# A change to a kernel

A Trainium2 kernel in Tile for eight cores. Each change is traced through the code before it is run; then its result is given, and at the end why.

## The inputs

From the reference program:

~~~python
kernel_name = 'mk_conv_attn_hybrid_d2_conv_nchw512_r2_e1adaa'
~~~

The reference program's inputs, by name, type and shape, before any split over the cores:

~~~text
x: bfloat16 [4, 256, 32, 32]
L0_conv_wk: bfloat16 [128, 256]
L0_conv_bk: bfloat16 [128]
L0_conv_wv: bfloat16 [128, 256]
L0_conv_bv: bfloat16 [128]
L0_conv_wq: bfloat16 [128, 256]
L0_conv_bq: bfloat16 [128]
L0_conv_wwg: bfloat16 [128, 128]
L0_conv_bn1_g: bfloat16 [128]
L0_conv_bn1_b: bfloat16 [128]
L0_conv_bn1_m: bfloat16 [128]
L0_conv_bn1_v: bfloat16 [128]
L0_conv_wout: bfloat16 [256, 128]
L0_conv_bout: bfloat16 [256]
L0_conv_bn2_g: bfloat16 [256]
L0_conv_bn2_b: bfloat16 [256]
L0_conv_bn2_m: bfloat16 [256]
L0_conv_bn2_v: bfloat16 [256]
L1_attn_w_qkv: bfloat16 [256, 768]
L1_attn_w_out: bfloat16 [256, 256]
L1_attn_b_out: bfloat16 [256]
L1_ffn_Wr: bfloat16 [256, 8]
L1_ffn_W1: bfloat16 [8, 256, 1024]
L1_ffn_b1: bfloat16 [8, 1024]
L1_ffn_W2: bfloat16 [8, 1024, 256]
L1_ffn_b2: bfloat16 [8, 256]
~~~

## The kernel

This version passes the check below.

~~~python
import numpy as np
import ml_dtypes
import concourse.bass as bass
from concourse import mybir
from concourse.kernels.custom_comms.operand import get_peer_info
from concourse.libnrt import PhysicalAddress, logical_to_physical_core_id
BF = mybir.dt.bfloat16
F32 = mybir.dt.float32
F32R = mybir.dt.float32r
I32 = mybir.dt.int32
I16 = mybir.dt.int16
U32 = mybir.dt.uint32
AF = mybir.ActivationFunctionType
ALU = mybir.AluOpType
AX = mybir.AxisListType
ET = mybir.EngineType
def input_shard_spec():
    return {"x": (("core_a", "core_b"), None, None, None)}
def kernel(tc, ins, outs):
    nc = tc.nc
    out = outs[0]
    mm = nc.tensor.matmul
    V_, A_, G_ = nc.vector, nc.scalar, nc.gpsimd
    cst = np.zeros((128, 532), dtype=np.float32)
    cst[:, 0:128] = np.eye(128)
    cst[:, 128:256] = np.triu(np.ones((128, 128)), 1)
    cst[:, 256:384] = np.eye(128) - 1.0 / 256.0
    cst[:, 384:512] = -1.0 / 256.0
    cst[:, 512:520] = 1.0 / 256.0
    cst[:, 520:528] = np.arange(8)[None, :]
    cst[:, 528:532] = np.kron(np.eye(4), np.ones((32, 1)))
    cst_d = nc.inline_tensor(cst.astype(ml_dtypes.bfloat16), name="cst_table")
    with (
        tc.sbuf_pool(name="cp", bufs=1) as cp,
        tc.sbuf_pool(name="wp", bufs=1) as wp,
        tc.psum_pool(name="pp", bufs=1) as psum,
        tc.manual_schedule(engines={ET.PE, ET.DVE, ET.Activation, ET.Pool}),
    ):
        names = iter(range(10 ** 6))
        def bank(b, shape=(128, 512), dtype=F32):
            return psum.tile(list(shape), dtype, name=f"b{b}_{next(names)}", offset=2048 * b)
        xf = ins["x"][0].rearrange("(g p) h w -> p g (h w)", p=128)
        xb = cp.tile([128, 2, 1024], BF, name="xb")
        cstt = cp.tile([128, 532], BF, name="cstt")
        wkvq = cp.tile([128, 3, 256], BF, name="wkvq")
        pra = cp.tile([2, 128], BF, name="pra")
        bkr = cp.tile([1, 128], BF, name="bkr")
        prb = cp.tile([16, 128], BF, name="prb")
        prc = cp.tile([80, 128], BF, name="prc")
        wout = cp.tile([128, 2, 128], BF, name="wout")
        wwg = cp.tile([128, 128], BF, name="wwg")
        wqkv = cp.tile([128, 2, 768], BF, name="wqkv")
        awo = cp.tile([128, 2, 256], BF, name="awo")
        wr = cp.tile([128, 2, 8], BF, name="wr")
        def row(k, n=1):
            return ins[k][:].rearrange("(g p) -> g p", g=n)
        nc.sync.dma_start(out=wkvq[:, 2], in_=ins["L0_conv_wq"][:, :])
        nc.scalar.dma_start(out=cstt[:, 0:128], in_=cst_d[:, 0:128])
        G_.dma_start(out=pra[1:2, :], in_=row("L0_conv_bq"))
        nc.sync.dma_start(out=xb[:, :, 0:512], in_=xf[:, :, 0:512])
        nc.scalar.dma_start(out=xb[:, :, 512:1024], in_=xf[:, :, 512:1024])
        G_.dma_start(out=wkvq[:, 1], in_=ins["L0_conv_wv"][:, :])
        nc.scalar.dma_start(out=wqkv[:], in_=ins["L1_attn_w_qkv"][:, :].rearrange("(g p) f -> p g f", p=128))
        nc.sync.dma_start(out=pra[0:1, :], in_=row("L0_conv_bv"))
        G_.dma_start(out=wkvq[:, 0], in_=ins["L0_conv_wk"][:, :])
        nc.sync.dma_start(out=bkr[:], in_=row("L0_conv_bk"))
        G_.dma_start(out=cstt[:, 128:532], in_=cst_d[:, 128:532])
        rows = {"bn1_v": (3, 1), "bn2_v": (12, 2), "bn1_g": (0, 1), "bn2_g": (6, 2), "bn1_b": (1, 1), "bn1_m": (2, 1),
                "bout": (4, 2), "bn2_b": (8, 2), "bn2_m": (10, 2)}
        for k, (r, n) in rows.items():
            eng = G_ if k in ("bn1_b", "bn1_m", "bout") else nc.sync
            eng.dma_start(out=prb[r:r + n, :], in_=row("L0_conv_" + k, n))
        nc.sync.dma_start(out=prb[14:16, :], in_=row("L1_attn_b_out", 2))
        nc.sync.dma_start(out=wout[:], in_=ins["L0_conv_wout"][:, :].rearrange("(g p) c -> p g c", p=128))
        G_.dma_start(out=wwg[:], in_=ins["L0_conv_wwg"][:, :])
        nc.sync.dma_start(out=wr[:], in_=ins["L1_ffn_Wr"][:, :].rearrange("(g p) f -> p g f", p=128))
        nc.sync.dma_start(out=prc[0:64, :], in_=ins["L1_ffn_b1"][:, :].rearrange("e (m p) -> (e m) p", p=128))
        nc.sync.dma_start(out=awo[:], in_=ins["L1_attn_w_out"][:, :].rearrange("(g p) f -> p g f", p=128))
        nc.sync.dma_start(out=prc[64:80, :], in_=ins["L1_ffn_b2"][:, :].rearrange("e (c p) -> (e c) p", p=128))
        A_.preload_act_table_set("natural_log_exp_and_others")
        ident = cstt[:, 0:128]
        tri = cstt[:, 128:256]
        cen = cstt[:, 256:384]
        neg = cstt[:, 384:512]
        inv256 = cstt[:, 512:513]
        iota8 = cstt[:, 520:528]
        heads = cstt[:, 528:532]
        iota2 = cp.tile([128, 1024], I16, name="iota2")
        G_.iota(iota2[:], [[2, 1024]], base=0, channel_multiplier=0, allow_small_or_imprecise_dtypes=True)
        hb_pool = G_.partition_id() % 2
        onesb = cp.tile([128, 128], BF, name="onesb")
        V_.memset(onesb[:], 1.0)
        xg = [cp.tile([128, 1536], BF, name=f"xg{k}") for k in range(2)]
        for k in range(2):
            V_.memset(xg[k][:, 1024:1536], 0.0)
        hb_dve = V_.partition_id() % 2
        eps5 = cp.tile([128, 1], F32, name="eps5")
        V_.memset(eps5[:], 1e-5)
        ln16 = cp.tile([128, 1], F32, name="ln16")
        V_.memset(ln16[:], -float(np.log(16.0)))
        yes = [cp.tile([128, 2, 512], BF, name=f"ye{i}") for i in range(2)]
        for y_ in yes:
            V_.memset(y_[:], 0.0)
        W1 = wp.tile([128, 8, 2, 1024], BF, name="W1")
        W2 = wp.tile([128, 8, 8, 256], BF, name="W2")
        every = [[wp.tile([128, 8, 256], BF, name=f"every{c}{h}") for h in range(2)] for c in range(2)]
        tb = cp.tile([128, 2, 1024], BF, name="tb")
        tbo = cp.tile([128, 2, 512], BF, name="tbo")
        wc = cp.tile([128, 2, 768], BF, name="wc")
        wrc = cp.tile([128, 2, 2, 8], BF, name="wrc")
        prf = cp.tile([128, 96], F32, name="prf")
        bvq = cp.tile([128, 2], F32, name="bvq")
        QT = cp.tile([128, 2, 512], BF, name="QT")
        KT = cp.tile([128, 2, 1024], BF, name="KT")
        KTs = cp.tile([128, 256], BF, name="KTs")
        Vt = cp.tile([128, 8, 256], BF, name="Vt")
        OT = cp.tile([128, 2, 512], BF, name="OT")
        t2 = [cp.tile([128, 512], BF, name=f"t2{c}") for c in range(2)]
        sq2 = [cp.tile([128, 512], BF, name=f"sq2{c}") for c in range(2)]
        with (
            tc.sbuf_pool(name="s1p", bufs=1) as sp,
            tc.sbuf_pool(name="s1e", bufs=8) as ep,
            tc.sbuf_pool(name="atp", bufs=14) as ap_,
            tc.sbuf_pool(name="ato", bufs=1) as ao_,
        ):
            psw = bank(7)
            for i in range(8):
                mm(psw[:], lhsT=onesb[:], rhs=xg[0][:, 1024:1536], start=True, stop=True)
            identr = sp.tile([128, 128], F32R, name="identr")
            G_.tensor_copy(identr[:], ident)
            wT = sp.tile([128, 3, 256], BF, name="wT")
            def wtrans(i, b):
                pt = bank(b, (128, 256), BF)
                for g in range(2):
                    nc.tensor.transpose(pt[:, g * 128:(g + 1) * 128], wkvq[:, i, g * 128:(g + 1) * 128], ident)
                V_.tensor_copy(wT[:, i], pt[:])
            vr = sp.tile([128, 1024], F32R, name="vr")
            qr = sp.tile([128, 1024], F32R, name="qr")
            def proj(i, s, b):
                pq = bank(b)
                for g in range(2):
                    mm(pq[:], lhsT=wT[:, i, g * 128:(g + 1) * 128], rhs=xb[:, g, s * 512:(s + 1) * 512], start=(g == 0), stop=(g == 1))
                return pq
            wtrans(2, 6)
            psb = bank(4, (128, 2), BF)
            nc.tensor.transpose(psb[:], pra[:], ident[0:2, 0:2])
            V_.tensor_copy(bvq[:], psb[:])
            wtrans(1, 7)
            pq0 = proj(2, 0, 0)
            A_.activation(qr[:, 0:512], pq0[:], AF.Identity, bias=bvq[:, 1:2])
            pq1 = proj(2, 1, 1)
            V_.tensor_scalar(qr[:, 512:1024], pq1[:], bvq[:, 1:2], None, op0=ALU.add)
            pv0 = proj(1, 0, 2)
            A_.activation(vr[:, 0:512], pv0[:], AF.Identity, bias=bvq[:, 0:1])
            wtrans(0, 5)
            pv1 = proj(1, 1, 3)
            A_.activation(vr[:, 512:1024], pv1[:], AF.Identity, bias=bvq[:, 0:1])
            kT = sp.tile([128, 8, 128], F32, name="kT")
            Sb = [4, 0, 2]
            Es, rzs = {}, {}
            Ss = {}
            def smm(nb):
                S = Ss[nb] = bank(Sb[nb % 3], (128, 1024))
                for s in range(2):
                    sl = slice(s * 512, s * 512 + 512)
                    mm(S[:, sl], lhsT=vr[:, nb * 128:(nb + 1) * 128], rhs=qr[:, sl], start=True, stop=True)
            def sexp(nb):
                nm = ep.tile([128, 1], F32, name="nm")
                V_.tensor_reduce(nm[:], Ss[nb][:], axis=AX.X, op=ALU.max, negate=True)
                E = ap_.tile([128, 1024], BF, tag="P", name="E")
                Z = ep.tile([128, 1], F32, name="Z")
                A_.activation(E[:], Ss[nb][:], AF.Exp, bias=nm[:], accum_out=Z[:])
                Es[nb] = (E, Z)
            def norm1(nb, eng=G_):
                rz = ep.tile([128, 1], F32, name="rz")
                V_.reciprocal(rz[:], Es[nb][1][:])
                ks = ep.tile([128, 128], BF, name="ks")
                eng.tensor_scalar(ks[:], kT[:, nb], rz[:], None, op0=ALU.mult)
                rzs[nb] = ks
            pks = {}
            def kproj(hf):
                pk = pks[hf] = bank(6 + hf, (128, 4, 128))
                mm(pk[:], lhsT=onesb[0:1, :], rhs=bkr[:].unsqueeze(1).to_broadcast([1, 4, 128]), start=True, stop=False)
                for j in range(4):
                    nb = hf * 4 + j
                    for g in range(2):
                        mm(pk[:, j], lhsT=xb[:, g, nb * 128:(nb + 1) * 128], rhs=wT[:, 0, g * 128:(g + 1) * 128], start=False, stop=(j == 3 and g == 1))
            def kcopy(hf):
                A_.copy(kT[:, hf * 4:hf * 4 + 4].rearrange("p a b -> p (a b)"), pks[hf][:].rearrange("p a b -> p (a b)"))
            def av1(nb):
                for s in range(2):
                    mm(pav[s][:], lhsT=rzs[nb][:], rhs=Es[nb][0][:, s * 512:(s + 1) * 512], start=(nb == 0), stop=(nb == 7))
            sv = cp.tile([128, 3], F32, name="sv")
            s1 = cp.tile([128, 1], F32, name="s1")
            s2 = cp.tile([128, 2], F32, name="s2")
            u = cp.tile([128, 1], F32, name="u")
            ub = cp.tile([128, 1], BF, name="ub")
            wos = sp.tile([128, 2, 128], BF, name="wos")
            wosT = sp.tile([128, 256], BF, name="wosT")
            woT = sp.tile([128, 256], BF, name="woT")
            wcmb = sp.tile([128, 256], BF, name="wcmb")
            bet0 = sp.tile([128, 2], F32, name="bet0")
            beta = sp.tile([128, 2], F32, name="beta")
            def prep1a():
                pp = bank(6, (128, 16), BF)
                nc.tensor.transpose(pp[:], prb[:], ident[0:16, 0:16])
                V_.tensor_copy(prf[:, 0:16], pp[:])
                G_.tensor_copy(sv[:, 0:1], prf[:, 3:4])
                G_.tensor_copy(sv[:, 1:3], prf[:, 12:14])
            def wload():
                G_.tensor_copy(W1[:, :, 0, 0:1], prf[:, 0:8].unsqueeze(2))
                G_.tensor_copy(W2[:, :, 0, 0:1], prf[:, 0:8].unsqueeze(2))
                for e in range(8):
                    nc.sync.dma_start(out=W1[:, e], in_=ins["L1_ffn_W1"][e].rearrange("(k p) h -> p k h", p=128))
                    nc.sync.dma_start(out=W2[:, e], in_=ins["L1_ffn_W2"][e].rearrange("(m p) c -> p m c", p=128))
            def prep1b():
                A_.activation(sv[:], sv[:], AF.Ln, bias=eps5[:])
                A_.activation(sv[:], sv[:], AF.Exp, scale=-0.5)
            def prep1c():
                V_.tensor_mul(s2[:], sv[:, 1:3], prf[:, 6:8])
                V_.tensor_mul(s1[:], sv[:, 0:1], prf[:, 0:1])
            def prep1d(g):
                G_.tensor_scalar(wos[:, g], wout[:, g], s2[:, g:g + 1], None, op0=ALU.mult)
            def prep1e():
                G_.tensor_mul(u[:], prf[:, 2:3], s1[:])
                G_.tensor_sub(ub[:], prf[:, 1:2], u[:])
                G_.tensor_sub(bet0[:], prf[:, 4:6], prf[:, 10:12])
                G_.tensor_mul(bet0[:], bet0[:], s2[:])
                G_.tensor_add(bet0[:], bet0[:], prf[:, 8:10])
            def centre(g, b, o, w, pt=None, q=0):
                pt = pt or bank(b)
                for k in range(2):
                    mm(pt[:, q:q + w], lhsT=(cen if k == g else neg), rhs=wqkv[:, k, o:o + w], start=(k == 0), stop=(k == 1))
                return pt
            smm(0)
            smm(1)
            pcv = bank(7)
            for g in range(2):
                centre(g, 7, 512, 256, pcv, g * 256)
            smm(2)
            kproj(0)
            A_.copy(wc[:, :, 512:768], pcv[:].rearrange("p (g f) -> p g f", g=2))
            sexp(0)
            kcopy(0)
            kproj(1)
            sexp(1)
            kcopy(1)
            smm(3)
            norm1(0)
            sexp(2)
            prep1a()
            pav = [bank(6), bank(7)]
            smm(4)
            av1(0)
            norm1(1)
            sexp(3)
            prep1b()
            smm(5)
            av1(1)
            norm1(2)
            wload()
            sexp(4)
            prep1c()
            smm(6)
            av1(2)
            norm1(3)
            prep1d(0)
            sexp(5)
            smm(7)
            av1(3)
            norm1(4)
            prep1d(1)
            sexp(6)
            av1(4)
            norm1(5)
            prep1e()
            sexp(7)
            po = {}
            def residual(s):
                for g in range(2):
                    po[s, g] = bank(2 * s + g)
                    mm(po[s, g][:], lhsT=ident, rhs=xb[:, g, s * 512:(s + 1) * 512], start=True, stop=False)
            residual(1)
            av1(5)
            pp = bank(4, (128, 256), BF)
            for g in range(2):
                nc.tensor.transpose(pp[:, g * 128:(g + 1) * 128], wos[:, g], ident)
            norm1(6, V_)
            V_.tensor_scalar(woT[:], pp[:], s1[:], None, op0=ALU.mult)
            V_.tensor_copy(wosT[:], pp[:])
            pc = bank(5)
            mm(pc[:, 0:256], lhsT=wwg[:], rhs=woT[:], start=True, stop=True)
            for g in range(2):
                mm(pc[:, 256 + g:257 + g], lhsT=wosT[:, g * 128:(g + 1) * 128], rhs=ub[:], start=True, stop=True)
            norm1(7, V_)
            V_.tensor_copy(wcmb[:], pc[:, 0:256])
            av1(6)
            residual(0)
            av1(7)
            V_.tensor_add(beta[:], pc[:, 256:258], bet0[:])
            c0 = centre(0, 4, 0, 512)
            av = [sp.tile([128, 512], BF, name=f"av{s}") for s in range(2)]
            A_.copy(av[0][:], pav[0][:])
            V_.tensor_copy(av[1][:], pav[1][:])
            sq = sp.tile([128, 2, 1024], BF, name="sq")
            for s in range(2):
                for g in range(2):
                    mm(po[s, g][:], lhsT=wcmb[:, g * 128:(g + 1) * 128], rhs=av[s][:], start=False, stop=True)
            A_.copy(wc[:, 0, 0:512], c0[:])
            c1 = centre(1, 5, 0, 512)
            h0, h1 = slice(0, 512), slice(512, 1024)
            A_.activation(tb[:, 0, h0], po[0, 0][:], AF.Relu, bias=beta[:, 0:1])
            V_.tensor_scalar(tb[:, 1, h0], po[0, 1][:], beta[:, 1:2], 0.0, op0=ALU.add, op1=ALU.max)
            A_.activation(tb[:, 0, h1], po[1, 0][:], AF.Relu, bias=beta[:, 0:1])
            A_.activation(tb[:, 1, h1], po[1, 1][:], AF.Relu, bias=beta[:, 1:2])
            V_.tensor_mul(sq[:, :, h0], tb[:, :, h0], tb[:, :, h0])
            G_.tensor_copy(tbo[:], tb[:, :, bass.ds(hb_pool * 512, 512)])
            V_.tensor_mul(sq[:, :, h1], tb[:, :, h1], tb[:, :, h1])
            A_.copy(wc[:, 1, 0:512], c1[:])
            st = [bank(0, (128, 8)), bank(1, (128, 8))]
            rt = sp.tile([128, 8], F32, name="rt")
            rtr = sp.tile([128, 8], F32R, name="rtr")
            rtf = rtr[:].bitcast(F32)
            m2 = sp.tile([128, 8], F32, name="m2")
            def stats(i, src, s):
                for b in range(4 * s, 4 * s + 4):
                    for k in range(2):
                        mm(st[i][:, b:b + 1], lhsT=src[:, k, b * 128:(b + 1) * 128], rhs=inv256, start=(k == 0), stop=(k == 1))
            def kproj2(g, s, b):
                pk = bank(b)
                for k in range(2):
                    mm(pk[:], lhsT=wc[:, k, 256 + g * 128:256 + (g + 1) * 128], rhs=tb[:, k, s * 512:(s + 1) * 512], start=(k == 0), stop=(k == 1))
                return pk
            def qproj(g, b):
                pq = bank(b)
                for k in range(2):
                    mm(pq[:], lhsT=wc[:, k, g * 128:(g + 1) * 128], rhs=tbo[:, k], start=(k == 0), stop=(k == 1))
                return pq
            stats(0, tb, 0)
            stats(1, sq, 0)
            stats(0, tb, 1)
            stats(1, sq, 1)
            A_.activation(m2[:], st[0][:], AF.Square)
            V_.tensor_sub(rt[:], st[1][:], m2[:])
            V_.tensor_scalar(rt[:], rt[:], 0.0, None, op0=ALU.max)
            Ku = sp.tile([128, 1024], F32, name="Ku")
            Ku1 = sp.tile([128, 1024], F32, name="Ku1")
            Qu = sp.tile([128, 2, 512], F32, name="Qu")
            A_.activation(rt[:], rt[:], AF.Ln, bias=eps5[:])
            A_.activation(rtr[:], rt[:], AF.Exp, scale=-0.5)
            rt16 = cp.tile([128, 2], F32, name="rt16")
            A_.activation(rt16[:], rt[:, 0:2], AF.Exp, scale=-0.5, bias=ln16[:])
            pq0 = qproj(0, 4)
            V_.tensor_copy(Qu[:, 0], pq0[:])
            rto = sp.tile([128, 4], F32R, name="rto")
            V_.tensor_copy(rto[:], rtr[:, bass.ds(hb_dve * 4, 4)])
            pk0 = [kproj2(0, 0, 6), None]
            A_.copy(KT[:, 0, 0:256], pk0[0][:, 0:256])
            A_.copy(Ku[:, 256:512], pk0[0][:, 256:512])
            def qscale(b):
                qrep = bank(b)
                for b in range(4):
                    mm(qrep[:, b * 128:(b + 1) * 128], lhsT=rto[:, b:b + 1].to_broadcast([128, 128]), rhs=identr[:], start=True, stop=True)
                return qrep
            pk0[1] = kproj2(0, 1, 7)
            A_.copy(Ku[:, 512:1024], pk0[1][:])
            qrep = qscale(1)
            pk1 = [kproj2(1, 0, 0), None]
            A_.copy(Ku1[:, 0:512], pk1[0][:])
            V_.tensor_mul(QT[:, 0], Qu[:, 0], qrep[:])
            def krep(b):
                rep_ = bank(b, (128, 1024))
                for b in range(8):
                    mm(rep_[:, b * 128:(b + 1) * 128], lhsT=rtr[:, b:b + 1].to_broadcast([128, 128]), rhs=identr[:], start=True, stop=True)
                return rep_
            krs = []
            def k0scale():
                krs.append(krep(6))
                V_.tensor_mul(KT[:, 0, 256:1024], Ku[:, 256:1024], krs[0][:, 256:1024])
            def q1():
                pq = qproj(1, 1)
                V_.tensor_copy(Qu[:, 1], pq[:])
                qrep = qscale(0)
                V_.tensor_mul(QT[:, 1], Qu[:, 1], qrep[:])
            def prep5(b):
                pp = bank(b, (128, 80), BF)
                nc.tensor.transpose(pp[:], prc[:], ident[0:80, 0:80])
                V_.tensor_copy(prf[:, 16:96], pp[:])
            def prep6(b):
                pc = bank(b, (128, 16))
                for g in range(2):
                    for k in range(2):
                        mm(pc[:, g * 8:8 + g * 8], lhsT=(cen if k == g else neg), rhs=wr[:, k], start=(k == 0), stop=(k == 1))
                pcv = pc[:].rearrange("p (g e) -> p g e", g=2)
                V_.tensor_copy(wrc[:, :, 0], pcv)
                V_.tensor_tensor(wrc[:, :, 1], pcv, wrc[:, :, 0], op=ALU.subtract)
            def kg1():
                pk1[1] = kproj2(1, 1, 1)
                V_.tensor_copy(Ku1[:, 512:1024], pk1[1][:])
            def k1scale():
                V_.tensor_mul(KT[:, 1], Ku1[:], krs[0][:])
                V_.tensor_mul(KTs[:], KT[:, 0, 0:256], krs[0][:, 0:256])
            def vstep(v, b):
                pv = bank(b, (128, 2, 256))
                for j in range(2):
                    for k in range(2):
                        mm(pv[:, j], lhsT=tb[:, k, (2 * v + j) * 128:(2 * v + j + 1) * 128], rhs=wc[:, k, 512:768], start=(k == 0), stop=(k == 1))
                V_.tensor_tensor(Vt[:, 2 * v:2 * v + 2], pv[:], rtf[:, 2 * v:2 * v + 2].unsqueeze(2).to_broadcast([128, 2, 256]), op=ALU.mult)
            for c in range(2):
                for h in range(2):
                    G_.memset(every[c][h][:, 1:8], 0.0)
            its = [(g, jb) for g in range(2) for jb in range(8)]
            Ps, acc = {}, {}
            slots = iter([4, 2] * 3 + [4, 6, 2] * 20)
            def scores(it):
                g, jb = it
                for pr in range(2):
                    S = bank(next(slots), (128, 2, 512))
                    for j in range(2):
                        h = pr * 2 + j
                        mm(S[:, j], lhsT=KT[32 * h:32 * h + 32, g, jb * 128:(jb + 1) * 128], rhs=QT[32 * h:32 * h + 32, g], start=True, stop=True)
                    P = ap_.tile([128, 2, 512], BF, tag="P", name="P")
                    A_.activation(P[:], S[:], AF.Exp, scale=(rt16[:, jb:jb + 1] if it in its[:2] else 1.0 / 16.0))
                    Ps[it, pr] = P
            def avs(it, prs=(0, 1)):
                g, jb = it
                if jb == 0 and 0 in prs:
                    acc[g] = [bank(0), bank(1)]
                a = acc[g]
                hh = [h for pr in prs for h in (2 * pr, 2 * pr + 1)]
                for h in hh:
                    mm(a[1][32 * h:32 * h + 32], lhsT=onesb[:, 0:32], rhs=Ps[it, h // 2][:, h % 2], start=(jb == 0), stop=(jb == 7), tile_position=(0, 32 * h))
                for h in hh:
                    mm(a[0][32 * h:32 * h + 32], lhsT=Vt[:, jb, g * 128 + 32 * h:g * 128 + 32 * h + 32], rhs=Ps[it, h // 2][:, h % 2], start=(jb == 0), stop=(jb == 7), tile_position=(0, 32 * h))
                if jb < 7 and prs[-1] == 1:
                    for t in a:
                        mm(t[:], lhsT=xg[0][:, 1024:1152], rhs=xg[0][:, 1024:1536], start=False, stop=False)
            rd = [ao_.tile([128, 512], F32, name=f"rd{g}") for g in range(2)]
            nu = ao_.tile([128, 512], F32, name="nu")
            dn = ao_.tile([128, 512], F32, name="dn")
            LIMIT = 60.0
            bnd = ao_.tile([128, 2, 2], F32, name="bnd")
            bprod = ao_.tile([128, 2], F32, name="bprod")
            bprb = ao_.tile([128, 2], BF, name="bprb")
            bmax = ao_.tile([1, 1], F32, name="bmax")
            flag = ao_.tile([1, 1], I32, name="flag")
            def bound_a():
                G_.tensor_copy(KT[:, 0, 0:256], KTs[:])
                for i, t, n in ((0, QT, 512), (1, KT, 1024)):
                    src, w = sq[:, :, 0:n], n
                    V_.tensor_scalar(src.bitcast(I16), t[:].bitcast(I16), 0x7FFF, None, op0=ALU.bitwise_and)
                    while w > 128:
                        w //= 2
                        V_.tensor_max(src[:, :, 0:w], src[:, :, 0:w], src[:, :, w:2 * w])
                    V_.tensor_reduce(bnd[:, i], src[:, :, 0:w], axis=AX.X, op=ALU.max)
                V_.tensor_mul(bprod[:], bnd[:, 0], bnd[:, 1])
                V_.tensor_copy(bprb[:], bprod[:])
            def bound_b():
                pb = bank(next(slots), (1, 8))
                for g in range(2):
                    mm(pb[:, 4 * g:4 * g + 4], lhsT=bprb[:, g:g + 1], rhs=heads, start=True, stop=True)
                V_.tensor_reduce(bmax[:], pb[:], axis=AX.X, op=ALU.max)
                V_.tensor_scalar(flag[:], bmax[:], 16.0 * LIMIT, None, op0=ALU.is_gt)
            def norm_g0():
                V_.tensor_copy(dn[:], acc[0][1][:])
                V_.tensor_copy(nu[:], acc[0][0][:])
                V_.reciprocal(rd[0][:], dn[:])
                V_.tensor_mul(OT[:, 0], nu[:], rd[0][:])
            def exact_attention():
                QTf = QT[:].rearrange("p g n -> p (g n)")
                KTf = KT[:].rearrange("p g n -> p (g n)")
                OTf = OT[:].rearrange("p g n -> p (g n)")
                with tc.For_i(0, 8, 1) as it:
                    g = it // 4
                    po_ = bank(by, (128, 128))
                    xq = ao_.tile([128, 128], BF, name="xq")
                    xk = ap_.tile([128, 1024], BF, tag="P", name="xk")
                    xv = ap_.tile([128, 8, 128], BF, tag="P", name="xv")
                    V_.tensor_copy(xq[:], QTf[:, bass.ds(it * 128, 128)])
                    V_.tensor_copy(xk[:], KTf[:, bass.ds(g * 1024, 1024)])
                    V_.tensor_copy(xv[:], Vt[:, :, bass.ds(g * 128, 128)])
                    for h in range(4):
                        hp = slice(32 * h, 32 * h + 32)
                        S = bank(bx, (128, 1024))
                        for s in range(2):
                            mm(S[:, s * 512:(s + 1) * 512], lhsT=xq[hp, :], rhs=xk[hp, s * 512:(s + 1) * 512], start=True, stop=True)
                        nm = ao_.tile([128, 1], F32, name="xnm")
                        V_.tensor_reduce(nm[:], S[:], axis=AX.X, op=ALU.max, negate=True)
                        V_.tensor_scalar(nm[:], nm[:], 1.0 / 16.0, None, op0=ALU.mult)
                        E = ap_.tile([128, 1024], BF, tag="P", name="xE")
                        Z = ao_.tile([128, 1], F32, name="xZ")
                        A_.activation(E[:], S[:], AF.Exp, scale=1.0 / 16.0, bias=nm[:], accum_out=Z[:])
                        V_.reciprocal(Z[:], Z[:])
                        V_.tensor_scalar(E[:], E[:], Z[:], None, op0=ALU.mult)
                        pt = bank(by + 1, (128, 8, 128), BF)
                        for j in range(8):
                            nc.tensor.transpose(pt[:, j], E[:, j * 128:(j + 1) * 128], ident)
                        EtT = ap_.tile([128, 8, 128], BF, tag="P", name="xT")
                        V_.tensor_copy(EtT[:], pt[:])
                        for j in range(8):
                            mm(po_[hp], lhsT=xv[:, j, 32 * h:32 * h + 32], rhs=EtT[:, j], start=(j == 0), stop=(j == 7), tile_position=(0, 32 * h))
                    V_.tensor_copy(OTf[:, bass.ds(it * 128, 128)], po_[:])
            scores(its[0])
            k0scale()
            vstep(0, 0)
            scores(its[1])
            kg1()
            k1scale()
            scores(its[2])
            vstep(1, 0)
            vstep(2, 1)
            scores(its[3])
            vstep(3, 0)
            scores(its[4])
            q1()
            prep5(1)
            prep6(0)
            pend = its[:5]
            def drain(n):
                while len(pend) > n:
                    p = pend.pop(0)
                    avs(p)
                    if p == (0, 7):
                        norm_g0()
            for i, it in enumerate(its[5:], 5):
                drain(max(4 - max(i - 6, 0), 2))
                scores(it)
                pend.append(it)
                if i == 5:
                    bound_a()
                if i == 8:
                    bound_b()
            drain(2)
            _, (fl,) = nc.values_load_multi_w_load_instructions(
                flag[0:1, :], engines=[ET.PE, ET.Activation, ET.DVE, ET.Pool, ET.SP], min_val=0, max_val=1, skip_runtime_bounds_check_because="a comparison gives 0 or 1")
            b0 = next(slots)
            po2 = [bank(b0), bank(b0 + 1)]
            bx, by = [b for b in (2, 4, 6) if b != b0]
            def outproj_a():
                for c in range(2):
                    mm(po2[c][:], lhsT=ident, rhs=tbo[:, c], start=True, stop=False)
                    mm(po2[c][:], lhsT=awo[:, 0, c * 128:(c + 1) * 128], rhs=OT[:, 0], start=False, stop=False)
            def outproj_b(s):
                sl = slice(s * 256, s * 256 + 256)
                for c in range(2):
                    mm(po2[c][:, sl], lhsT=awo[:, 1, c * 128:(c + 1) * 128], rhs=OT[:, 1, sl], start=False, stop=(s == 1))
            with tc.If(fl) as cmp:
                avs(its[-2])
                avs(its[-1])
                exact_attention()
                outproj_a()
                for s in range(2):
                    outproj_b(s)
            with cmp.Else():
                avs(its[-2])
                outproj_a()
                avs(its[-1], (0,))
                avs(its[-1], (1,))
                A_.activation(rd[1][:], acc[1][1][:], AF.Ln)
                for s in range(2):
                    sl = slice(s * 256, s * 256 + 256)
                    A_.activation(rd[1][:, sl], rd[1][:, sl], AF.Exp, scale=-1.0)
                    V_.tensor_mul(OT[:, 1, sl], acc[1][0][:, sl], rd[1][:, sl])
                    outproj_b(s)
            A_.activation(t2[0][:], po2[0][:], AF.Identity, bias=prf[:, 14:15])
            V_.tensor_scalar(t2[1][:], po2[1][:], prf[:, 15:16], None, op0=ALU.add)
            A_.activation(sq2[0][:], t2[0][:], AF.Square)
            V_.tensor_mul(sq2[1][:], t2[1][:], t2[1][:])
        with tc.sbuf_pool(name="qp", bufs=1) as qp, tc.sbuf_pool(name="l2p", bufs=1) as lp:
            z2t = [qp.tile([128, 256], BF, name=f"z2t{c}") for c in range(4)]
            Pd = [qp.tile([128, 1024], BF, name=f"Pd{c}") for c in range(4)]
            yT = qp.tile([128, 2, 1536], BF, name="yT")
            G = [qp.tile([128, 2, 512], BF, name=f"G{i}") for i in range(4)]
            regs = qp.tile([128, 16], I32, name="regs")
            regsd = qp.tile([128, 16], I32, name="regsd")
            if True:
                def warm(t, n, w=512):
                    for _ in range(n):
                        mm(t[:, 0:w], lhsT=onesb[:], rhs=xg[0][:, 1024:1024 + w], start=True, stop=True)
                dummy = bank(0)
                warm(dummy, 6, 128)
                pl = bank(5, (128, 4, 8))
                for c in range(4):
                    n = 0
                    for k in range(2):
                        for hl in range(2):
                            mm(pl[:, c], lhsT=t2[k][:, c * 128:(c + 1) * 128], rhs=wrc[:, k, hl], start=(n == 0), stop=(n == 3))
                            n += 1
                ptr = bank(4, (128, 4, 256), BF)
                for c in range(4):
                    for k in range(2):
                        nc.tensor.transpose(ptr[:, c, k * 128:(k + 1) * 128], t2[k][:, c * 128:(c + 1) * 128], ident)
                st2 = bank(6, (128, 2, 4))
                for i, src in ((0, t2), (1, sq2)):
                    for c in range(4):
                        for k in range(2):
                            mm(st2[:, i, c:c + 1], lhsT=src[k][:, c * 128:(c + 1) * 128], rhs=inv256, start=(k == 0), stop=(k == 1))
                mx = lp.tile([128, 4, 8], F32, name="mx")
                ix = lp.tile([128, 4, 8], U32, name="ix")
                for c in range(4):
                    V_.max(mx[:, c], pl[:, c])
                for c in range(4):
                    V_.max_index(ix[:, c], mx[:, c], pl[:, c])
                oh = lp.tile([128, 2, 4, 8], BF, name="oh")
                gt = lp.tile([128, 2, 4, 8], BF, name="gt")
                i8 = iota8.unsqueeze(1).to_broadcast([128, 4, 8])
                for i in range(2):
                    V_.tensor_tensor(oh[:, i], i8, ix[:, :, i:i + 1].to_broadcast([128, 4, 8]), op=ALU.is_equal)
                for i in range(2):
                    V_.tensor_tensor(gt[:, i], i8, ix[:, :, i:i + 1].to_broadcast([128, 4, 8]), op=ALU.is_gt)
                sd = lp.tile([128, 2, 4, 8], BF, name="sd")
                V_.tensor_add(sd[:, 0], oh[:, 0], oh[:, 1])
                V_.tensor_add(gt[:, 0], gt[:, 0], gt[:, 1])
                pr = bank(7, (128, 4, 8))
                sel, lts = sd[:, 0], gt[:, 0]
                warm(dummy, 4, 128)
                prf_ = pr[:].rearrange("p a b -> p (a b)")
                for c in range(4):
                    mm(pr[:], lhsT=onesb[:], rhs=lts[:, c:c + 1].to_broadcast([128, 4, 8]), start=(c == 0), stop=False)
                for c in range(4):
                    mm(pr[:, c], lhsT=tri, rhs=sel[:, c], start=False, stop=(c == 3))
                    if c < 3:
                        mm(pr[:, c + 1:4], lhsT=onesb[:], rhs=sel[:, c:c + 1].to_broadcast([128, 3 - c, 8]), start=False, stop=False)
                pc = bank(5, (128, 2, 8))
                for i, src in ((0, sel), (1, lts)):
                    for c in range(4):
                        mm(pc[:, i], lhsT=onesb[:], rhs=src[:, c], start=(c == 0), stop=(c == 3))
                warm(dummy, 5)
                V_.tensor_sub(sd[:, 1], oh[:, 0], oh[:, 1])
                rs = lp.tile([128, 4], F32, name="rs")
                ed = lp.tile([128, 4], F32, name="ed")
                A_.activation(rs[:], st2[:, 0], AF.Square)
                V_.tensor_sub(rs[:], st2[:, 1], rs[:])
                V_.tensor_sub(ed[:], mx[:, :, 1], mx[:, :, 0])
                V_.tensor_scalar(rs[:], rs[:], 0.0, None, op0=ALU.max)
                A_.activation(rs[:], rs[:], AF.Ln, bias=eps5[:])
                A_.activation(rs[:], rs[:], AF.Exp, scale=-0.5)
                pp = lp.tile([128, 2, 4, 8], F32, name="pp")
                psd = lp.tile([128, 2, 4], F32, name="psd")
                V_.tensor_tensor(pp[:], sd[:], pr[:].unsqueeze(1).to_broadcast([128, 2, 4, 8]), op=ALU.mult)
                nb_ = lp.tile([128, 4], F32, name="nb")
                V_.scalar_tensor_tensor(nb_[:], in0=st2[:, 0], scalar=-1.0, in1=rs[:], op0=ALU.mult, op1=ALU.mult)
                V_.tensor_reduce(psd[:], pp[:], axis=AX.X, op=ALU.add)
                for c in (0, 1):
                    A_.activation(z2t[c][:], ptr[:, c], AF.Identity, scale=rs[:, c:c + 1], bias=nb_[:, c:c + 1])
                Pa = lp.tile([128, 3, 1024], I16, name="Pa")
                Pb = lp.tile([128, 2, 1024], BF, name="Pb")
                for c in (1, 2, 3):
                    A_.activation(Pa[:, c - 1], iota2[:], AF.Abs, scale=-1.0, bias=psd[:, 0, c:c + 1])
                V_.tensor_mul(ed[:], ed[:], rs[:])
                p2 = lp.tile([128, 2, 4], F32, name="p2")
                V_.tensor_add(p2[:, 0], psd[:, 0], psd[:, 1])
                V_.tensor_sub(p2[:, 1], psd[:, 0], psd[:, 1])
                pab = lp.tile([128, 4], F32, name="pab")
                V_.scalar_tensor_tensor(pab[:], in0=psd[:, 1], scalar=-1.0, in1=psd[:, 1], op0=ALU.mult, op1=ALU.max)
                px = [bank(i) for i in range(4)]
                A_.activation(ed[:], ed[:], AF.Exp)
                gwarm = lp.tile([128, 4], F32, name="gwarm")
                A_.activation(gwarm[:], ed[:], AF.Gelu)
                for i in range(2):
                    V_.tensor_scalar(Pb[:, i], iota2[:], p2[:, i, 0:1], None, op0=ALU.is_equal)
                V_.tensor_add(Pd[0][:], Pb[:, 0], Pb[:, 1])
                V_.tensor_scalar(regs[:, 0:8], pc[:, 0], 1.0, None, op0=ALU.max)
                V_.tensor_copy(regs[:, 8:16], pc[:, 1])
                def disp(c):
                    for i in range(4):
                        mm(px[i][:], lhsT=z2t[c][:, (i % 2) * 128:(i % 2) * 128 + 128], rhs=Pd[c][:, (i // 2) * 512:(i // 2) * 512 + 512], start=(c == 0), stop=(c == 3))
                disp(0)
                V_.tensor_scalar(Pd[1][:], Pa[:, 0], pab[:, 1:2], None, op0=ALU.is_equal)
                for c in (2, 3):
                    V_.tensor_scalar(z2t[c][:], ptr[:, c], rs[:, c:c + 1], nb_[:, c:c + 1], op0=ALU.mult, op1=ALU.add)
                disp(1)
                for c in (2, 3):
                    V_.tensor_scalar(Pd[c][:], Pa[:, c - 1], pab[:, c:c + 1], None, op0=ALU.is_equal)
                    disp(c)
                g01 = lp.tile([128, 2, 4], F32, name="g01")
                V_.tensor_scalar(g01[:, 0], ed[:], 1.0, None, op0=ALU.add)
                V_.reciprocal(g01[:, 0], g01[:, 0])
                V_.tensor_mul(g01[:, 1], ed[:], g01[:, 0])
                Pg = [lp.tile([128, 1024], BF, name=f"Pg{c}") for c in range(4)]
                def pgate(c):
                    Pg0 = lp.tile([128, 1024], BF, name="Pg_a")
                    Pg1 = lp.tile([128, 1024], BF, name="Pg_b")
                    yield lambda: V_.tensor_scalar(Pg0[:], iota2[:], p2[:, 0, c:c + 1], g01[:, 0, c:c + 1], op0=ALU.is_equal, op1=ALU.mult)
                    yield lambda: V_.tensor_scalar(Pg1[:], iota2[:], p2[:, 1, c:c + 1], g01[:, 1, c:c + 1], op0=ALU.is_equal, op1=ALU.mult)
                    yield lambda: V_.tensor_add(Pg[c][:], Pg0[:], Pg1[:])
                pieces = [f for c in range(4) for f in pgate(c)]
                pieces.pop(0)()
                pieces.pop(0)()
                for s in range(2):
                    A_.copy(xg[0][:, s * 512:(s + 1) * 512], px[2 * s][:])
                    V_.tensor_copy(xg[1][:, s * 512:(s + 1) * 512], px[2 * s + 1][:])
                V_.tensor_copy(regsd[:], regs[:])
            NOCHK = "counts and prefix sums of 1024 routed pairs lie in 0..1024"
            _, vals = nc.values_load_multi_w_load_instructions(
                regs[0:1, :], engines=[ET.PE, ET.Activation, ET.Pool], min_val=0, max_val=1024, skip_runtime_bounds_check_because=NOCHK)
            _, vald = nc.values_load_multi_w_load_instructions(
                regsd[0:1, :], engines=[ET.DVE], min_val=0, max_val=1024, skip_runtime_bounds_check_because=NOCHK)
            yS = [lp.tile([128, 2, 256], BF, name=f"yS{i}") for i in range(4)]
            with (
                tc.sbuf_pool(name="fp", bufs=2) as fp,
            ):
                srs, xes, hs = {}, {}, {}
                hbank = iter([4, 5, 6, 7] * 40)
                def setup(e):
                    srs[e] = {}
                    for nm_, eng, vv in (("pe", nc.tensor, vals), ("act", nc.scalar, vals), ("dve", nc.vector, vald)):
                        r = eng.shape_register(e)
                        eng.move_shape([r], [[(1, vv[e]), (1, 1), (1, 1), (1, 1)]])
                        srs[e][nm_] = r
                    hs[e] = [fp.tile([128, 512], BF, name=f"h{m}") for m in range(8)]
                def xload(e):
                    xes[e] = fp.tile([128, 2, 512], BF, name="xe", bufs=3)
                    for k in range(2):
                        V_.tensor_copy(xes[e][:, k], xg[k][:, bass.ds(vald[8 + e], 512)])
                def w1(e, m):
                    pe, act = srs[e]["pe"], srs[e]["act"]
                    ph = bank(next(hbank))
                    for k in range(2):
                        mm(ph[:].shape_from_register(pe), lhsT=W1[:, e, k, m * 128:(m + 1) * 128],
                           rhs=(xg[k][:, 0:512] if e == 0 else xes[e][:, k]).shape_from_register(pe), start=(k == 0), stop=(k == 1))
                    A_.activation(hs[e][m][:].shape_from_register(act), ph[:].shape_from_register(act), AF.Gelu, bias=prf[:, 16 + e * 8 + m:17 + e * 8 + m])
                pys = {}
                def w2(e, c, m):
                    pe, dv = srs[e]["pe"], srs[e]["dve"]
                    if m == 0:
                        pys[c] = bank(c)
                    py = pys[c]
                    mm(py[:].shape_from_register(pe), lhsT=W2[:, e, m, c * 128:(c + 1) * 128],
                       rhs=hs[e][m][:].shape_from_register(pe), start=(m == 0), stop=(m == 7))
                    if m == 7:
                        V_.tensor_scalar(yes[e % 2][:, c].shape_from_register(dv), py[:].shape_from_register(dv), prf[:, 80 + 2 * e + c:81 + 2 * e + c], None, op0=ALU.add)
                    if m == 7 and c == 1:
                        eng, vv = (G_, vals) if e < 6 else (V_, vald)
                        eng.tensor_copy(yT[:, :, bass.ds(vv[8 + e], 512)], yes[e % 2][:])
                def gfill(i):
                    pg = bank(next(hbank), (128, 2, 512), BF)
                    for j in range(2):
                        for c in range(4):
                            nc.tensor.transpose(pg[:, j, c * 128:(c + 1) * 128], Pg[c][:, (2 * i + j) * 128:(2 * i + j + 1) * 128], ident)
                    V_.tensor_copy(G[i][:], pg[:])
                setup(0)
                for m in range(8):
                    w1(0, m)
                xload(1)
                xload(2)
                for e in range(8):
                    if e < 7:
                        setup(e + 1)
                    if e + 2 < 8 and e:
                        xload(e + 2)
                    for m in range(8):
                        if e < 7:
                            w1(e + 1, m)
                        for q in (2 * m, 2 * m + 1):
                            w2(e, q // 8, q % 8)
                        if e < 4 and m in (1, 4, 6) and pieces:
                            pieces.pop(0)()
                        if (e, m) in ((4, 3), (5, 1), (5, 5), (6, 1)):
                            gfill({(4, 3): 0, (5, 1): 1, (5, 5): 2, (6, 1): 3}[e, m])
                for i in range(4):
                    pt = bank(next(hbank), (128, 2, 256), BF)
                    for j in range(2):
                        for c in range(2):
                            nc.tensor.transpose(pt[:, j, c * 128:(c + 1) * 128], yT[:, c, (2 * i + j) * 128:(2 * i + j + 1) * 128], ident)
                    if i % 2 == 0:
                        A_.copy(yS[i][:], pt[:])
                    else:
                        V_.tensor_copy(yS[i][:], pt[:])
                for h in range(2):
                    hs_ = slice(h * 256, h * 256 + 256)
                    for c in range(2):
                        pf = bank(c + 2 * h, (128, 256))
                        for i in range(8):
                            mm(pf[:], lhsT=yS[i // 2][:, i % 2, c * 128:(c + 1) * 128], rhs=G[i // 2][:, i % 2, hs_], start=(i == 0), stop=(i == 7))
                        V_.tensor_add(every[c][h][:, 0], pf[:], t2[c][:, hs_])
            ov = out[:, :, :, :].rearrange("b (g p) (s q h) w -> g q p b s (h w)", p=128, s=2, q=2)
            pieces = [(c, h) for h in range(2) for c in range(2)]
            theirs = [every[c][h][:, 1:8] for c, h in pieces]
            with tc.collective(replica_groups=[list(range(8))], shared_outs=theirs, sems=4) as cc:
                for arm in tc.SwitchCoreId([ET.Pool], n=128):
                    r = arm.logical % 8
                    base_core = arm.logical - r
                    def route(a, b):
                        return get_peer_info(PhysicalAddress.from_phys(logical_to_physical_core_id(a)), PhysicalAddress.from_phys(logical_to_physical_core_id(b)))
                    if r == 0:
                        cc.wait_entry_barrier(synchronizes=theirs)
                    for k, (c, h) in enumerate(pieces):
                        if r:
                            info = route(arm.logical, base_core)
                            cc.remote_dma(every[c][h][:, r], every[c][h][:, 0], remote_sem=cc.sems[k],
                                          pid=info.peer_pid, routing_id=info.peer_routing_id, dma_engine_mask=info.peer_dma_mask)
                        else:
                            tot = sum(bin(route(base_core + j, base_core).peer_dma_mask).count("1") for j in range(1, 8))
                            cc.wait_inc(cc.sems[k], tot, acquire=[every[c][h][:, 1:8]])
            for k, (c, h) in enumerate(pieces):
                for i in range(2):
                    (nc.sync, nc.scalar)[i].dma_start(out=ov[c, h][:, :, i], in_=every[c][h][:].rearrange("p (b s) f -> p b s f", s=2)[:, :, i])
~~~

## The check

Each version is built for the chip and then run in the instruction-level simulator with its race detector on. The run must end, and the outputs must be finite and agree with the reference within bounds. A version can fail by a data race, a semaphore race, a deadlock, NaN or inf, wrong values, a read of memory that it has not written, or a refusal by the build. The simulator fills memory that was never written with NaN and refuses most reads of bytes that still belong to an earlier tile. Tile gives a tile its slot at its first write; tiles of one tag take their slots in the order in which the code first writes them, while other ready work may be reordered; a deadlock over slots is found when the kernel is built. The race detector takes semaphore waits and drains, with what follows from them, as order. Queue order serves between TensorE's matmuls and transposes, except in the row-tile case below; on another engine it does not order a compute instruction's write after an earlier compute instruction's read, whatever the distance. It also counts as data races, when nothing orders them, two engines on one PSUM bank and 32-partition quadrant, reads included; two matmuls from different row tiles of one tiling mode into one bank and quadrant; and two Pool instructions in which different Q7 cores both read or both write the same 16 partitions, the cores being counted from each operand's start partition. A wait on an engine's compute instruction covers its earlier compute instructions. Most reads of SBUF or PSUM bytes last written under another tensor's name are refused, padding included.

## Change 1, to the kernel above

~~~diff
--- before.py
+++ after.py
@@ -378,9 +378,10 @@
                 krs.append(krep(6))
                 V_.tensor_mul(KT[:, 0, 256:1024], Ku[:, 256:1024], krs[0][:, 256:1024])
             def q1():
-                pq = qproj(1, 1)
+                b = next(slots)
+                pq = qproj(1, b)
                 V_.tensor_copy(Qu[:, 1], pq[:])
-                qrep = qscale(0)
+                qrep = qscale(b + 1)
                 V_.tensor_mul(QT[:, 1], Qu[:, 1], qrep[:])
             def prep5(b):
                 pp = bank(b, (128, 80), BF)
@@ -394,8 +395,8 @@
                 pcv = pc[:].rearrange("p (g e) -> p g e", g=2)
                 V_.tensor_copy(wrc[:, :, 0], pcv)
                 V_.tensor_tensor(wrc[:, :, 1], pcv, wrc[:, :, 0], op=ALU.subtract)
-            def kg1():
-                pk1[1] = kproj2(1, 1, 1)
+            def kg1(b):
+                pk1[1] = kproj2(1, 1, b)
                 V_.tensor_copy(Ku1[:, 512:1024], pk1[1][:])
             def k1scale():
                 V_.tensor_mul(KT[:, 1], Ku1[:], krs[0][:])
@@ -411,7 +412,7 @@
                     G_.memset(every[c][h][:, 1:8], 0.0)
             its = [(g, jb) for g in range(2) for jb in range(8)]
             Ps, acc = {}, {}
-            slots = iter([4, 2] * 3 + [4, 6, 2] * 20)
+            slots = iter([4, 2] * 4 + [6, 4, 2] * 20)
             def scores(it):
                 g, jb = it
                 for pr in range(2):
@@ -432,9 +433,9 @@
                     mm(a[1][32 * h:32 * h + 32], lhsT=onesb[:, 0:32], rhs=Ps[it, h // 2][:, h % 2], start=(jb == 0), stop=(jb == 7), tile_position=(0, 32 * h))
                 for h in hh:
                     mm(a[0][32 * h:32 * h + 32], lhsT=Vt[:, jb, g * 128 + 32 * h:g * 128 + 32 * h + 32], rhs=Ps[it, h // 2][:, h % 2], start=(jb == 0), stop=(jb == 7), tile_position=(0, 32 * h))
-                if jb < 7 and prs[-1] == 1:
-                    for t in a:
-                        mm(t[:], lhsT=xg[0][:, 1024:1152], rhs=xg[0][:, 1024:1536], start=False, stop=False)
+                if g == 1 and jb < 7:
+                    for h in range(4):
+                        mm(a[0][32 * h:32 * h + 32], lhsT=xg[0][:, 1024:1056], rhs=xg[0][:, 1024:1536], start=False, stop=False, tile_position=(0, 32 * h))
             rd = [ao_.tile([128, 512], F32, name=f"rd{g}") for g in range(2)]
             nu = ao_.tile([128, 512], F32, name="nu")
             dn = ao_.tile([128, 512], F32, name="dn")
@@ -504,31 +505,32 @@
             k0scale()
             vstep(0, 0)
             scores(its[1])
-            kg1()
+            vstep(1, 1)
+            scores(its[2])
+            vstep(2, 0)
+            vstep(3, 1)
+            scores(its[3])
+            kg1(0)
             k1scale()
-            scores(its[2])
-            vstep(1, 0)
-            vstep(2, 1)
-            scores(its[3])
-            vstep(3, 0)
-            scores(its[4])
-            q1()
-            prep5(1)
-            prep6(0)
-            pend = its[:5]
+            pend = its[:4]
             def drain(n):
                 while len(pend) > n:
                     p = pend.pop(0)
                     avs(p)
                     if p == (0, 7):
                         norm_g0()
-            for i, it in enumerate(its[5:], 5):
-                drain(max(4 - max(i - 6, 0), 2))
+            for i, it in enumerate(its[4:], 4):
+                drain(max(4 - max(i - 5, 0), 2))
                 scores(it)
                 pend.append(it)
-                if i == 5:
+                if i == 4:
+                    q1()
+                if i == 6:
+                    b = next(slots)
+                    prep5(b)
+                    prep6(b + 1)
                     bound_a()
-                if i == 8:
+                if i == 9:
                     bound_b()
             drain(2)
             _, (fl,) = nc.values_load_multi_w_load_instructions(
~~~

### Trace

1. The diff, in order.
 - `q1` takes its bank from `next(slots)`: `qproj` goes to bank b and `qscale` to b+1 (formerly 1 and 0).
 - `kg1` takes a bank argument.
 - `slots` becomes `[4, 2] * 4 + [6, 4, 2] * 20`.
 - In `avs` the zero matmuls run only for g == 1, only into `a[0]`, as four 32-column tiles.
 - The prologue places vstep 0..3 in banks 0,1,0,1, then `kg1(0)` and `k1scale()`, after four score steps. The loop starts at its[4]. `q1` moves to i == 4, `prep5`/`prep6`/`bound_a` to i == 6 and `bound_b` to i == 9.

2. Slots by hand. its[0] to its[3] take the eight leading entries: 4,2 each. The cycle 6,4,2 is then consumed as follows.
 - its4: 6,4. q1: 2 (banks 2 and 3). its5: 6,4. its6: 2,6. prep: 4 (banks 4 and 5). its7: 2,6. its8: 4,2. its9: 6,4. bound_b: 2.
 - its10: 6,4. its11: 2,6. its12: 4,2. its13: 6,4. its14: 2,6. its15: 4,2.
 - That is 24 + 3 = 27 draws, nine full cycles. So `b0` = 6, po2 sits in banks 6 and 7, and `[b for b in (2, 4, 6) if b != b0]` gives bx = 2, by = 4. The unpacking gets exactly two values.

3. Is `krep(6)` overwritten before its last reader? `krs[0]` holds banks 6 and 7. Its readers are `k0scale` and `k1scale`, the latter now after scores(its[3]). The first draw of 6 is its4 pr0, later in the code than `k1scale`. The four `[4, 2]` pairs keep the preceding scores off banks 6 and 7, and the PE write waits for the DVE reads. Closed.

4. Banks 0 and 1 in the prologue. Before vstep(0, 0), bank 0 held `pk1[0]`, which `A_.copy(Ku1[:, 0:512], ...)` reads. Before vstep(1, 1), bank 1 held `qrep`, read by the `QT[:, 0]` multiply. vstep(2, 0) follows the DVE read of vstep 0; vstep(3, 1) follows that of vstep 1; kg1(0) follows that of vstep 2. The accumulators take 0 and 1 at avs(its[0]), first reached at i == 5, after kg1's `V_.tensor_copy(Ku1[:, 512:1024], ...)`. All earlier readers precede in the code, so the tracked dependencies give waits that can be met.

5. Operands before first use.
 - its[0] and its[1] read `KT[:, 0, 0:256]`, copied before. its[2] reads columns from 256, made by `k0scale`.
 - `Ku1` is complete (ACT half, then kg1) before `k1scale`, which fills `KT[:, 1]` and `KTs`.
 - `QT[:, 1]` is written in q1 at i == 4, and the first scores to read it are scores(its[8]).
 - All of `Vt` is written before avs(its[0]).
 - `prf[:, 16:96]` and `wrc` are written at i == 6; their readers come after attention.
 - `slots` exists before q1 is called, and the kernel-level `b` is captured by no helper, since `bank`, `qscale` and `krep` have their own.

6. q1 in banks 2 and 3. The earlier tile there is its3's pr1 scores, read by an ACT exp. The PE waits for that. pq (2 KiB) and qrep (2 KiB) are read by DVE in `V_.tensor_copy(Qu[:, 1], pq[:])` and the `QT[:, 1]` multiply, whose single PSUM input is qrep. The next owner of 2 and 3 is its6 pr0, which waits for both. Could that wait form a cycle? DVE needs only PE work issued before its6, so no.

7. prep5 and prep6 in banks 4 and 5. The earlier owner is its5 pr1 (4); the next is its8 pr0 (4). Between them DVE drains pp and pc with instructions placed before `bound_a`'s DVE work. The widths fit: 80 bf16 and 16 fp32 per partition.

8. Row tiles. Score matmuls contract over partitions 32h to 32h+31, so h sets the row tile. Each S tile gives j = 0 and j = 1 separate banks. With a three-entry cycle bank 4 sees different h over time: its4 pr1 writes h = 2 there, its8 pr0 h = 0. Can two such writes be unordered? Each reuse lies behind the ACT exp (or DVE read) of the previous occupant, which itself waited for the PE. Ordered, so the Trainium skill's PSUM page warning about different row tiles in one bank does not apply to a concurrent pair.

9. The new zero matmuls: `mm(a[0][32 * h:32 * h + 32], lhsT=xg[0][:, 1024:1056], rhs=xg[0][:, 1024:1536], start=False, ...)`. Columns 1024:1536 of `xg` were memset to 0.0 and later writes touch only 0:1024, so zero is added. Shape [128, 32] with `tile_position=(0, 32 * h)` matches the preceding Vt matmuls; K = 128 keeps one row tile, and the h outputs lie in different quadrants.
 Is the accumulation state sound? At its[8] (jb = 0) all four h have already issued start=True in `a[0]`, one quadrant each. By the skill's PSUM page the clear covers the bank and the quadrants written, so other h are untouched. No zero matmul occurs at jb = 7, so the split calls `avs(its[-1], (0,))` and `(1,)` add none. Dropping `prs[-1] == 1` changes nothing, because the only partial calls have jb = 7. Removing the g = 0 and `a[1]` zero additions leaves the sums alone.

10. Drain schedule. i = 4: limit 4, pend 4, no avs; after append 5. i = 5: limit 4, avs(its0). i = 6: limit 3, two avs. i ≥ 7: limit 2. After the loop pend is 3 and `drain(2)` leaves its14 and its15, as the If and Else expect. its7 is popped before its8, so norm_g0 reads `acc[0]` before `acc[1]` takes banks 0 and 1. Pending P tiles peak at 5 × 2 = 10 against `bufs=14`; the oldest are released by avs calls placed before the allocation that needs them.

11. bound_a at i == 6. Pool's `KT[:, 0, 0:256]` overwrite follows the its[0] and its[1] reads and the `KTs` read in code; the element accesses are tracked. DVE then reads `QT` both halves (q1 done) and `KT`. `sq`, the scratch, was last read by stats. bound_b at i == 9 consumes bprb, produced earlier.

12. If branches and after. With b0 = 6, exact_attention uses S in 2 and 3, po_ in 4 and pt in 5, disjoint from po2 (6, 7) and acc (0, 1). Banks 4 and 2 were last read by its15's exps before the branch. Afterwards `st2 = bank(6)` consumes t2 and sq2, which follow the po2 reads; `pr = bank(7)` comes later; `pl` (5) and `ptr` (4) follow the branch. No stale owner appears.

13. Forecast: no fault found. The riskiest new access is q1 in banks 2 and 3 between score tiles; it closes through the ACT exp of its3 before it and the DVE reads `Qu`/`QT[:, 1]` ahead of its6. The version should pass.

Verdict before the run: it passes the check (chance of passing: 90 in 100).

### Result

The version passed the check.

## Why change 1 passed

A near version deadlocked:

~~~text
concourse.bass_interp.DeadlockException: Deadlock detected!
Tile b6_50_628 (needed by I-629, InstMatmult from kernel.py::422) is waiting for a slot of tag 'offset=12288 bytes=4096 bufs=1 align_bytes=32' of pool 'pp' (bufs=1); all of that tag's slots are held by b6_40_569.
If the tiles on a line above must be live at the same time, raise bufs= for their tag or give some of them another tag.
If tiles on the same bytes must be live at the same time, give one of them other bytes, for example with offset= or a larger ring window.
Core 0, ins I-630, InstMatmult from kernel.py::422 deadlocked waiting for instruction I-629, InstMatmult from kernel.py::422 to start in instruction I-630
[cut]
~~~

From that version to this one:

~~~diff
--- before.py
+++ after.py
@@ -413,5 +413,5 @@
             its = [(g, jb) for g in range(2) for jb in range(8)]
             Ps, acc = {}, {}
-            slots = iter([4, 2] * 3 + [4, 6, 2] * 20)
+            slots = iter([4, 2] * 4 + [6, 4, 2] * 20)
             def scores(it):
                 g, jb = it
~~~

The riskiest place is the first score tile in bank 6. `krs.append(krep(6))` puts a 4096-byte tile in banks 6 and 7, last read by `k1scale` through `krs[0]`. The change moves `kg1(0)` and `k1scale()` behind `scores(its[3])`. `[4, 2] * 4` gives its[0] to its[3] eight draws on banks 4 and 2 only, so the first 6 goes to its[4], written after `k1scale()`.

The near version has `[4, 2] * 3 + [4, 6, 2] * 20`: six draws cover its[0] to its[2], and its[3] draws 4 and then 6. The message fits: offset 12288 is 2048 × 6, tile b6_50_628 waits for the slot held by b6_40_569. The first number after the bank counts the `bank` calls from 0: call 50 is the second score tile of its[3], and call 40 is `krep(6)`. That score matmul needs `k1scale` done; `k1scale` needs `Ku1[:, 512:1024]`, filled from `kg1(0)`'s matmuls, which stand behind the waiting matmul in TensorE's order under `tc.manual_schedule`. The circle is closed.

The rule comes from the message and the slot rule given under The check: a one-slot tag's next tile cannot start until the holder is released. In the starting kernel the old list was safe: `kg1()` and `k1scale()` preceded `scores(its[2])`, and 6 was first drawn for its[3].

On a chip. No chip run of this version is shown, and a pass in the simulator leaves that open.

The trace in hindsight. Step 3 decided it: the four `[4, 2]` pairs keep bank 6 untouched until `k1scale` has been written, and the near version's run confirms that this is the line that matters. Step 2's recount holds: 8 leading draws, then 27 in the cycle, so `b0` = 6, `bx` = 2, `by` = 4. Step 13 ranked `q1` in banks 2 and 3 as the riskiest access, while the near run places the narrow spot at bank 6. The pass settles the simulator's view of steps 4 to 8 and 10 for the path taken; `exact_attention`, built in the `tc.If(fl)` arm, is not shown to have been executed.

To carry over. When work that last reads a PSUM tile is moved behind further score steps, list the bank draws of each step and check that no draw of that tile's bank comes before its last reader, or before matmuls which that reader needs on the same in-order queue.
